# A change to a kernel

A Trainium2 kernel in raw Bass. Each change is traced through the code before it is run; then its result is given, and at the end why.

## The inputs

From the reference program:

~~~python
kernel_name = 'mk_gnn_preln_d4_gnn_r8_953ea3'
~~~

The reference program's inputs, by name, type and shape:

~~~text
x: float32 [12500, 16]
src: int32 [400000]
dst: int32 [400000]
edge_attr_8: float32 [400000, 8]
node_vec1: float32 [12500, 1]
L0_gnn_W1: float32 [16, 96]
L0_gnn_a_src1: float32 [3, 32]
L0_gnn_a_dst1: float32 [3, 32]
L0_gnn_b1: float32 [96]
L0_gnn_W2: float32 [96, 32]
L0_gnn_a_src2: float32 [1, 32]
L0_gnn_a_dst2: float32 [1, 32]
L0_gnn_b2: float32 [32]
L0_gnn_Wf: float32 [32, 16]
L0_gnn_bf: float32 [16]
L1_gnn_W1: float32 [64, 32]
L1_gnn_b1: float32 [64]
L1_gnn_W2: float32 [16, 64]
L1_gnn_b2: float32 [16]
L2_gnn_W_msg_tp: float32 [16, 8, 16]
L2_gnn_W_msg_lin: float32 [16, 16]
L2_gnn_W_upd_tp: float32 [16, 16, 16]
L2_gnn_W_upd_lin: float32 [16, 16]
L3_gnn_pre_w1: float32 [16, 256]
L3_gnn_pre_b1: float32 [256]
L3_gnn_pre_w2: float32 [256, 256]
L3_gnn_pre_b2: float32 [256]
L3_gnn_conv_w: float32 [256, 256]
L3_gnn_conv_b: float32 [256]
L3_gnn_post_w1: float32 [512, 256]
L3_gnn_post_b1: float32 [256]
L3_gnn_post_w2: float32 [256, 16]
L3_gnn_post_b2: float32 [16]
~~~

## The kernel

This version passes the check below. Parts that the changes do not touch are left out, as marked.

~~~python
from contextlib import ExitStack
import concourse.bass as bass
from concourse import mybir
F32 = mybir.dt.float32
I32 = mybir.dt.int32
BF16 = mybir.dt.bfloat16
ALU = mybir.AluOpType
ACT = mybir.ActivationFunctionType
AX = mybir.AxisListType
ds = bass.ds
P = 128
N = 12500
# ... lines 13 to 19 left out
SUB = 25
# ... lines 21 to 23 left out
HID = 256
SETS = 2
PER_SET = 5
assert EP * P == E and NCH * CH == EP
def bcast(ap, shape):
    return ap.to_broadcast(shape)
class Chain:
    def __init__(self, eng, sem, base=0):
        self.eng, self.sem, self.base, self.n = eng, sem, base, 0
    def __call__(self, ins):
        ins.then_inc(self.sem, 1)
        self.n += 1
        self.eng.wait_ge(self.sem, self.base + self.n)
def chunks(eng, count, peel, body, ring=2, tail=0):
    assert (count - peel - tail) % ring == 0
    for k in range(peel):
        body(k, k % ring)
    with eng.Fori(0, (count - peel - tail) // ring) as i:
        for j in range(ring):
            body(i * ring + (peel + j), (peel + j) % ring)
    for k in range(count - tail, count):
        body(k, k % ring)
def held(eng, *values):
    return [v if isinstance(v, int) else eng.snap(v) for v in values]
def first(k, n):
    return isinstance(k, int) and k < n
class Kernel:
# ... lines 51 to 57 left out
    def ps(self, name, shape, ctx):
        self.uid += 1
        return ctx.enter_context(self.nc.psum_tensor(f"{name}_{self.uid}", shape, F32))
    def sem(self, name, ctx):
        self.uid += 1
        s = ctx.enter_context(self.nc.semaphore(f"{name}_{self.uid}"))
        if s.num in self.sem_seen:
            self.sem_old.append(s)
        self.sem_seen.add(s.num)
        return s
# ... lines 68 to 78 left out
    def setup(self):
# ... lines 80 to 83 left out
        self.same = sb("same", [P, EP])
# ... lines 85 to 97 left out
        self.tail = sb("last_rows", [P, HID])
# ... lines 99 to 102 left out
        with ExitStack() as c:
# ... lines 104 to 112 left out
            pq = self.ps("bc", [P, 512], c)
            NB = EP // SUB
            samp = sb("samp", [P, NB], F32, c)
            samples = self.dram("samples", (P, NB))
            with self.block() as block:
# ... lines 118 to 146 left out
                def _(g):
                    g.memset(self.ident[:], 0.0).then_inc(s_pool, 1)
                    g.memset(self.lower[:], 1.0).then_inc(s_pool, 1)
                    g.iota(ioi[:], pattern=[[1, NT + 1]], base=0, channel_multiplier=NT).then_inc(s_pool, 1)
                    g.iota(pi[:], pattern=[[0, 1]], base=0, channel_multiplier=1).then_inc(s_pool, 1)
                    g.wait_ge(s_pool, 4)
                    g.affine_select(out=self.ident[:], in_=self.ident[:], compare_op=ALU.not_equal, fill=1.0,
                                    base=0, pattern=[[-1, P]], channel_multiplier=1).then_inc(s_pool, 1)
                    g.affine_select(out=self.lower[:], in_=self.lower[:], compare_op=ALU.is_gt, fill=0.0,
                                    base=0, pattern=[[-1, P]], channel_multiplier=1).then_inc(s_pool, 1)
                @block.vector
                def _(v):
# ... lines 159 to 163 left out
                    v.tensor_copy(samp[:], dstf[:, 0:EP:SUB]).then_inc(s_dve, 1)
                    v.tensor_copy(self.srcf[:], self.sidx[:])
                    v.tensor_copy(self.dst0_i[:], dsti[:, 0:1])
                    v.memset(self.same[:, 0:1], 0.0)
                    v.tensor_tensor(self.same[:, 1:EP], dstf[:, 1:EP], dstf[:, 0:EP - 1], ALU.is_equal)
# ... lines 169 to 187 left out
            g3 = sb("g3", [P, NT + 1, SUB], I32, c)
            tmp = sb("tmp", [P, NT], F32, c)
            pos = sb("pos", [P, NT], F32, c)
            s_v, s_i, s_g2u = (self.sem(x, c) for x in ("dve_chain", "indices", "samples_used"))
            s_g2, s_g3 = self.dsem("samples_in"), self.dsem("edges_in")
            with self.block() as block:
                @block.vector
                def _(v):
# ... lines 196 to 214 left out
                    for s in range(3):
# ... lines 216 to 219 left out
                        v.sem_inc(s_g2u, 1)
# ... lines 221 to 224 left out
                    g3f = cmp_[:].rearrange("p a b -> p (a b)")[:, 0:(NT + 1) * SUB].rearrange("p (a b) -> p a b", b=SUB)
                    w(v.tensor_tensor(g3f, g3[:], bcast(io[:].unsqueeze(2), [P, NT + 1, SUB]), ALU.is_lt))
                    w(v.tensor_reduce(rp[:], g3f, AX.X, ALU.add))
                    w(v.scalar_tensor_tensor(rp[:], blk_[:], float(SUB), rp[:], ALU.mult, ALU.add))
# ... lines 229 to 238 left out
                def _(g):
# ... lines 240 to 248 left out
                    rows = t["dst"].rearrange("(r c) -> r c", c=SUB)
# ... lines 250 to 252 left out
    def layer_norm(self):
        nc = self.nc
        with ExitStack() as c:
# ... lines 256 to 260 left out
            s_v, s_var, s_std = (self.sem(x, c) for x in ("dve_chain", "variance", "std"))
# ... lines 262 to 284 left out
    def linear(self, X, K, W, M, Y, bias=None, add=False):
# ... lines 286 to 288 left out
        assert groups * GT == NT
        with ExitStack() as c:
            pt = [self.ps(f"xT_ps{b}", [P, 2, 512], c) for b in range(2)]
            py = [self.ps(f"y_ps{b}", [P, 512], c) for b in range(2)]
# ... lines 293 to 295 left out
            s_t, s_c, s_y, s_o = (self.sem(x, c) for x in ("transposed", "copied", "product", "stored"))
            at = lambda b, i: pt[b][0:K, i // 4, (i % 4) * P:(i % 4 + 1) * P]
            loop = dict(peel=2, tail=2 - groups % 2)
            with self.block() as block:
                @block.gpsimd
                def _(pool):
                    def stage(g, b):
                        if not first(g, 2):
                            pool.wait_ge(s_t, g - 1)
                        pool.tensor_copy(xs[b][:], X[:, ds(g * GT, GT), 0:K]).then_inc(s_s, 1)
                    chunks(pool, groups, body=stage, **loop)
                @block.tensor
                def _(pe):
                    def turn(g, b):
                        pe.wait_ge(s_s, g + 1)
                        pe.sem_inc(s_p, 1)
                        if not first(g, 2):
                            pe.wait_ge(s_c, g - 1)
                            pe.sem_inc(s_p, 1)
                        for i in range(GT):
                            last = pe.transpose(at(b, i), xs[b][:, i, :], self.ident[:])
                        last.then_inc(s_t, 1)
                    def product(g, b):
                        if not (isinstance(g, int) and g == groups - 1):
                            turn(g + 1, 1 - b)
# ... lines 321 to 326 left out
                    turn(0, 0)
                    chunks(pe, groups, body=product, **loop)
                @block.scalar
                def _(a):
                    def copy(g, b):
# ... lines 332 to 335 left out
                        last = nc.scalar.activation(xT[b][0:K, 0:n4 * P], pt[b][0:K, 0, 0:n4 * P], ACT.Copy)
                        if GT > 4:
                            last = nc.scalar.activation(xT[b][0:K, 4 * P:GT * P], pt[b][0:K, 1, 0:(GT - 4) * P], ACT.Copy)
                        last.then_inc(s_c, 1)
                    chunks(a, groups, body=copy, **loop)
                @block.vector
                def _(v):
                    def store(g, b):
                        y = Y[:, ds(g * GT, GT), 0:M]
# ... lines 345 to 352 left out
                    chunks(v, groups, body=store, **loop)
# ... lines 354 to 371 left out
    def fixup(self, rows, W, tail, heads=0):
# ... lines 373 to 375 left out
        with ExitStack() as c:
            sb, ps, sem = (lambda n, s, d=F32: self.sb(n, s, d, c)), (lambda n, s: self.ps(n, s, c)), (lambda n: self.sem(n, c))
# ... lines 378 to 380 left out
            S = sb("sums", [P, 1 + P])
# ... lines 382 to 387 left out
            A = ps("transposed", [P, 4, P])
            B = ps("back", [P, 4, P])
            s_v, s_pe, s_vp, s_act, s_va = (sem(x) for x in (
                "dve_chain", "pe_done", "dve_for_pe", "exp_done", "dve_for_act"))
# ... lines 392 to 394 left out
            with self.block() as block:
# ... lines 396 to 408 left out
                def _(pe):
                    for n, (a, m) in enumerate(pieces):
                        pe.wait_ge(s_vp, 2 * n + 1)
                        last = pe.transpose(A[0:m, 0, :], tail[:, a:a + m], self.ident[:])
# ... lines 413 to 416 left out
                        last = pe.transpose(B[:, 0, 0:m], S[0:m, 1:1 + P], self.ident[0:m, 0:m])
# ... lines 418 to 430 left out
                def _(v):
# ... lines 432 to 435 left out
                    if heads:
# ... lines 437 to 439 left out
                        w(v.tensor_copy(heads_of(mx[:]), bcast(tail[:, W:R].unsqueeze(2), [P, heads, F])))
                    v.memset(M[:, 0:1], -BIG)
                    v.memset(S[:, 0:1], 0.0).then_inc(s_vp, 1)
                    for n, (a, m) in enumerate(pieces):
                        v.wait_ge(s_pe, 2 * n + 1)
                        if heads:
# ... lines 446 to 451 left out
                            w(v.tensor_tensor_scan(S[0:m, 1:1 + P], T[0:m, :], U[0:m, :], 0.0, ALU.mult, ALU.add))
                            w(v.tensor_tensor(T[0:m, :], M[0:m, 0:P], nc_[0:m, :], ALU.add))
                            w(v.tensor_scalar(M[0:m, 1:1 + P], T[0:m, :], -BIG, None, ALU.max))
                        else:
                            w(v.tensor_tensor_scan(S[0:m, 1:1 + P], self.flag[0:m, :], A[0:m, 0, :], 0.0, ALU.mult, ALU.add))
                        w(v.tensor_tensor(T[0:m, :], S[0:m, 0:P], self.cont[0:m, :], ALU.mult))
                        v.tensor_copy(S[0:m, 1:1 + P], T[0:m, :]).then_inc(s_vp, 1)
# ... lines 459 to 484 left out
    def gat_edges(self, tab, WT, heads, F, starts, rows, ad_col, histogram):
        nc = self.nc
        W = heads * (F + 1)
        R = W + heads
        with ExitStack() as c:
# ... lines 490 to 492 left out
            G = [sb(f"gathered{b}", [P, CH, WT]) for b in range(2)]
# ... lines 494 to 504 left out
            s_used, s_v, s_e, s_x, s_done, s_pass = (sem(x) for x in (
                "inputs_used", "dve_chain", "exponents_ready", "exp_done", "rows_ready", "pool_passed"))
# ... lines 507 to 510 left out
            if histogram:
# ... lines 512 to 519 left out
                hp = self.ps("histogram", [P, 512], c)
                s_io, s_oh, s_ohu = (sem(x) for x in ("iota", "onehots_ready", "onehots_used"))
                assert NT * P >= N and NT <= P
            with self.block() as block:
                @block.sync
                def _(sp):
                    def load(k, b):
                        at, used = held(sp, k * CH, k - 1)
                        if not first(k, 2):
                            sp.wait_ge(s_used, used)
                        sp.dma_start(IX[b][:], srcv[:, ds(at, CH)]).then_inc(s_ix[b], 16)
                        sp.dma_start(ST[b][:], stv[:, ds(at, CH), :]).then_inc(s_st[b], 16)
                    chunks(sp, NCH, 3, load)
                @block.gpsimd
                def _(g):
                    if histogram:
                        g.iota(ioi[:], pattern=[[1, P]], base=0, channel_multiplier=0).then_inc(s_io, 1)
                    g.indirect_dma_start(D0[:], None, tab, bass.IndirectOffsetOnAxis(ap=self.dst0_i[:], axis=0)).then_inc(s_d0, 16)
                    def gather(k, b):
                        g.wait_ge(s_ix[b], (k - b) * 8 + 16)
                        g.sem_inc(s_pass, 1)
                        for j in range(CH):
                            g.indirect_dma_start(G[b][:, j, :], None, tab, bass.IndirectOffsetOnAxis(
                                ap=IX[b][:, j:j + 1], axis=0)).then_inc(s_g[b], 16)
                    chunks(g, NCH, 3, gather)
                @block.vector
                def _(v):
                    w0 = Chain(v, s_v)
                    v.tensor_scalar(neg[:], self.same[:], 1.0, BIG, ALU.subtract, ALU.mult)
# ... lines 549 to 554 left out
                    K = [0]
# ... lines 556 to 570 left out
                    def compute(k, b):
                        w = Chain(v, s_v, w0.n + k * K[0] if not first(k, 1) else w0.n)
                        sm, ng = self.same[:, ds(k * CH, CH)], neg[:, ds(k * CH, CH)]
# ... lines 574 to 584 left out
                        w(v.tensor_tensor(AD_E(b), AD[b][:], G[b][:, :, 0:heads].rearrange("p c h -> p h c"), ALU.add))
# ... lines 586 to 599 left out
                        for h in range(heads):
                            w(v.tensor_tensor(PR[:], G[b][:, :, heads:heads + F].rearrange("p c f -> p f c"),
# ... lines 602 to 607 left out
                        v.tensor_copy(OUT[b][:, :, W:R], M[b][:, :, 1:1 + CH].rearrange("p h c -> p c h")).then_inc(s_done, 1)
                        v.sem_inc(s_used, 1)
                        if first(k, 1):
                            K[0] = w.n
                        assert w.n == K[0]
                    EE = sb("scores", [P, heads, CH])
                    AD_E = lambda b: EE[:]
                    chunks(v, NCH, 3, compute)
                    v.wait_ge(s_done, NCH)
                    v.tensor_copy(self.tail[:, 0:R], OUT[(NCH - 1) % 2][:, CH - 1, :])
                @block.scalar
                def _(a):
                    def exps(k, b):
                        at = k * CH if isinstance(k, int) else a.snap(k * CH)
                        a.wait_ge(s_e, k + 1)
                        nc.scalar.activation(X[:], X[:], ACT.Exp).then_inc(s_x, 1)
                        a.wait_ge(s_done, k + 1)
                        a.dma_start(outv[:, ds(at, CH), :], OUT[b][:]).then_inc(s_o[b], 16)
                    chunks(a, NCH, 3, exps)
                    for b in range(2):
                        a.wait_ge(s_o[b], 16 * ((NCH + 1 - b) // 2))
                if histogram:
                    @block.tensor
                    def _(pe):
                        def count(k, b):
# ... lines 633 to 641 left out
                        chunks(pe, NCH, 3, count)
# ... lines 643 to 664 left out
        self.fixup(rows, W, self.tail, heads)
    def gat_nodes(self, TN, heads, F, ad_col, rows, S):
        nc = self.nc
        W = heads * (F + 1)
        with ExitStack() as c:
# ... lines 670 to 675 left out
            s_v, s_a, s_x = (self.sem(n, c) for n in ("dve_chain", "exponents_ready", "exp_done"))
            with self.block() as block:
                @block.vector
                def _(v):
# ... lines 680 to 686 left out
                    for h in range(heads):
                        z, s = NE[:, :, h * (F + 1)], NE[:, :, h * (F + 1) + 1:(h + 1) * (F + 1)]
                        o = S[:, :, h * F:(h + 1) * F]
# ... lines 690 to 701 left out
    def selu(self, Y, W):
        nc = self.nc
        lam, alpha = 1.0507009873554805, 1.6732632423543772
        with ExitStack() as c:
            T = self.sb("negative_part", [P, NT, W], F32, c)
            s_v, s_a, s_x = (self.sem(n, c) for n in ("dve_chain", "negative_ready", "exp_done"))
# ... lines 708 to 720 left out
    def layer0(self):
        nc, t = self.nc, self.t
        F2 = 32
        with ExitStack() as c:
# ... lines 725 to 733 left out
            s_w, s_v, s_z = (self.sem(n, c) for n in ("weights_in", "dve_chain", "cleared"))
# ... lines 735 to 804 left out
    def scatter_buffers(self, c, find_first):
        sb, sem = (lambda n, s, d=F32: self.sb(n, s, d, c)), (lambda n: self.sem(n, c))
# ... lines 807 to 816 left out
            o.CNT = sb("earlier", [P, CH])
            o.DT = sb("row_change", [P, CH])
        o.row_ps = [self.ps(f"src_row{b}", [P, 512], c) for b in range(2)]
        o.sum_ps = self.ps("column_sum", [P, 2, 256], c)
        o.s_val, o.s_row, o.s_eq, o.s_sum, o.s_sv, o.s_ixs, o.s_chunk, o.s_pass = (sem(x) for x in (
            "edge_values_ready", "src_rows_ready", "equality_ready", "sums_ready", "sums_copied", "sum_rows_ready",
            "chunk_added", "pool_passed"))
        o.s_add = [self.dsem(f"added{s}") for s in range(SETS)]
        return o
    def scatter_pe(self, pe, o, k):
# ... lines 827 to 837 left out
        for q in range(o.groups):
# ... lines 839 to 847 left out
            last.then_inc(o.s_sum, 1)
            if q + 2 < o.groups:
                rows(q + 2)
    def scatter_dve(self, v, w, o, k, b):
        for q in range(o.groups):
            n = min(4, CH - 4 * q)
            v.wait_ge(o.s_row, k * o.groups + (q + 1))
            if not first(k, 1) or q >= 2:
                v.wait_ge(o.s_sum, k * o.groups + (q - 1))
# ... lines 857 to 864 left out
        if o.find_first:
# ... lines 866 to 869 left out
            w(v.tensor_copy(self.sidx[:, ds(k * CH, CH)], o.IXS[b][:]))
            v.sem_inc(o.s_ixs, 1)
        else:
            v.tensor_copy(o.IXS[b][:], self.sidx[:, ds(k * CH, CH)]).then_inc(o.s_ixs, 1)
    def scatter_act(self, a, o, k, b):
        if not first(k, 2):
            a.wait_ge(o.s_chunk, k - 1)
        for q in range(o.groups):
            n = min(4, CH - 4 * q)
            a.wait_ge(o.s_sum, k * o.groups + (q + 1))
            self.nc.scalar.activation(o.SV[b][:, 4 * q:4 * q + n, :], o.sum_ps[:, q % 2, 0:n * D].rearrange("p (a b) -> p a b", b=D),
                                      ACT.Copy).then_inc(o.s_sv, 1)
    def scatter_pool(self, g, o, k, b):
        g.wait_ge(o.s_ixs, k + 1)
        rounds = CH // PER_SET
        assert rounds % 2 == 1 and SETS == 2
        for q in range(rounds):
            s = (b + q) % SETS
            g.wait_ge(o.s_sv, k * o.groups + -(-(q + 1) * PER_SET // 4))
            g.sem_inc(o.s_pass, 1)
            if not first(k, 1) or q >= SETS:
                g.wait_ge(o.s_add[s], k * (rounds * 8 * PER_SET) + (q - s) * 8 * PER_SET)
                g.sem_inc(o.s_pass, 1)
            if q == 1 and not first(k, 1):
                g.sem_inc(o.s_chunk, 1)
# ... lines 895 to 931 left out
    def layer1(self):
        nc, t = self.nc, self.t
        HD = 64
        W = D + 1
        with ExitStack() as c:
# ... lines 937 to 944 left out
            with ExitStack() as c2:
# ... lines 946 to 949 left out
                s_w, s_v, s_z, s_a, s_x = (self.sem(n, c2) for n in ("weights_in", "dve_chain", "cleared", "degree_ready", "root_ready"))
# ... lines 951 to 995 left out
            with ExitStack() as c2:
# ... lines 997 to 1000 left out
                s_v = self.sem("dve_chain", c2)
# ... lines 1002 to 1010 left out
    def sheaf_edges(self, rows, W1z, W2b, b1, b2):
        nc = self.nc
        W = D + 1
        SG = 8
        CP = 16 * SG
        with ExitStack() as c:
            sb, sem = (lambda n, s, d=F32: self.sb(n, s, d, c)), (lambda n: self.sem(n, c))
            IX = [sb(f"src_index{b}", [P, CH], I32) for b in range(2)]
            G = [sb(f"gathered{b}", [P, CH, W]) for b in range(2)]
# ... lines 1020 to 1035 left out
            tp = self.ps("xyT_ps", [P, 512], c)
            pre = [self.ps(f"hidden_ps{b}", [P, 512], c) for b in range(2)]
            vp = [self.ps(f"vectors_ps{b}", [P, 512], c) for b in range(2)]
# ... lines 1039 to 1042 left out
            (s_used, s_v, s_xy, s_t, s_xt, s_pre, s_r, s_vm, s_vc, s_done, s_pass, s_stu) = (sem(x) for x in (
                "inputs_used", "dve_chain", "src_dst_ready", "transposed", "transposed_copied", "hidden_ready",
                "hidden_copied", "hidden_used", "vectors_copied", "rows_ready",
                "pool_passed", "starts_used"))
# ... lines 1047 to 1051 left out
            with self.block() as block:
                @block.sync
                def _(sp):
                    def load(k, b):
                        at, before, last = held(sp, k * CH, k - 1, k * 1)
                        if not first(k, 2):
                            sp.wait_ge(s_used, before)
                        sp.dma_start(IX[b][:], srcv[:, ds(at, CH)]).then_inc(s_ix[b], 16)
                        if not first(k, 1):
                            sp.wait_ge(s_stu, last)
                        sp.dma_start(ST[:], stv[:, ds(at, CH), :]).then_inc(s_st, 16)
                    chunks(sp, NCH, 3, load)
                @block.gpsimd
                def _(g):
                    g.indirect_dma_start(D0[:], None, self.tab17, bass.IndirectOffsetOnAxis(ap=self.dst0_i[:], axis=0)).then_inc(s_d0, 16)
                    def gather(k, b):
                        g.wait_ge(s_ix[b], (k - b) * 8 + 16)
                        g.sem_inc(s_pass, 1)
                        for j in range(CH):
                            g.indirect_dma_start(G[b][:, j, :], None, self.tab17, bass.IndirectOffsetOnAxis(
# ... lines 1072 to 1074 left out
                    chunks(g, NCH, 3, gather)
# ... lines 1076 to 1078 left out
                def _(pe):
# ... lines 1080 to 1107 left out
                    chunks(pe, NCH, 3, products)
                @block.scalar
                def _(a):
                    def step(k, b):
                        at = k * CH if isinstance(k, int) else a.snap(k * CH)
                        for q in range(SG):
# ... lines 1114 to 1116 left out
                            nc.scalar.activation(XT[:], tp[:], ACT.Copy).then_inc(s_xt, 1)
# ... lines 1118 to 1124 left out
                        a.wait_ge(s_done, k + 1)
                        a.dma_start(outv[:, ds(at, CH), :], OUT[b][:]).then_inc(s_o[b], 16)
                    chunks(a, NCH, 3, step)
# ... lines 1128 to 1130 left out
                def _(v):
# ... lines 1132 to 1136 left out
                    K = [0]
                    def compute(k, b):
                        w = Chain(v, s_v, w0.n + k * K[0] if not first(k, 1) else w0.n)
                        sm = self.same[:, ds(k * CH, CH)]
# ... lines 1141 to 1154 left out
                        v.tensor_copy(srcc[:], self.srcf[:, ds(k * CH, CH)])
                        v.tensor_copy(XY[:, 0:CH, 0:D], G[b][:, :, 1:W]).then_inc(s_xy, 1)
                        w(v.tensor_copy(SN[:], G[b][:, :, 0]))
                        v.sem_inc(s_used, 1)
# ... lines 1159 to 1182 left out
                        if not first(k, 1):
                            v.wait_ge(o.s_sum, k * o.groups)
                        w(v.tensor_tensor(o.VAL[:], Q[:, :, 0:D], bcast(DD[b][:].unsqueeze(2), [P, CH, D]), ALU.mult))
                        v.sem_inc(o.s_val, 1)
# ... lines 1187 to 1192 left out
                        v.sem_inc(s_done, 1)
# ... lines 1194 to 1196 left out
                        assert w.n == K[0]
                    chunks(v, NCH, 3, compute)
                    v.tensor_copy(self.tail[:, 0:D], OUT[(NCH - 1) % 2][:, CH - 1, :])
        self.fixup(rows, D, self.tail)
    def layer2(self):
        nc, t = self.nc, self.t
        NE_ = 8
        W = D + 1
        with ExitStack() as c:
# ... lines 1206 to 1210 left out
            with ExitStack() as c2:
                T17 = self.sb("T17", [P, NT, W], F32, c2)
                s_w, s_v = (self.sem(n, c2) for n in ("weights_in", "dve_chain"))
# ... lines 1214 to 1232 left out
            with ExitStack() as c2:
# ... lines 1234 to 1236 left out
                U = self.sb("update", [P, NT, D], F32, c2)
# ... lines 1238 to 1255 left out
                s_v = self.sem("dve_chain", c2)
# ... lines 1257 to 1262 left out
    def message_edges(self, Wm, NE_):
        nc = self.nc
        W = D + 1
        norm = (D * NE_) ** -0.5
        with ExitStack() as c:
# ... lines 1268 to 1277 left out
            tp = [self.ps(f"outerT_ps{b}", [P, 512], c) for b in range(2)]
            mp = [self.ps(f"message_ps{b}", [P, 512], c) for b in range(2)]
            s_in = [sem(f"inputs_in{b}") for b in range(2)]
            s_used, s_v, s_pm, s_t, s_pt, s_m, s_ms, o.s_src = (sem(x) for x in (
                "inputs_used", "dve_chain", "outer_ready", "transposed", "transposed_copied", "message_ready",
# ... lines 1283 to 1288 left out
            with self.block() as block:
                @block.sync
                def _(sp):
                    def load(k, b):
                        at, used = held(sp, k * CH, k - 1)
                        if not first(k, 2):
                            sp.wait_ge(s_used, used)
                        sp.dma_start(ST[b][:], stv[:, ds(at, CH), :]).then_inc(s_in[b], 16)
                        sp.dma_start(EA[b][:], eav[:, ds(at, CH), :]).then_inc(s_in[b], 16)
                    chunks(sp, NCH, 3, load)
                @block.gpsimd
                def _(g):
                    g.indirect_dma_start(D0[:], None, self.tab17, bass.IndirectOffsetOnAxis(ap=self.dst0_i[:], axis=0)).then_inc(s_d0, 16)
                    chunks(g, NCH, 3, lambda k, b: self.scatter_pool(g, o, k, b))
                @block.tensor
                def _(pe):
# ... lines 1305 to 1322 left out
                    def sums(k, q):
# ... lines 1324 to 1331 left out
                        last.then_inc(o.s_sum, 1)
# ... lines 1333 to 1349 left out
                    chunks(pe, NCH, 3, products)
                @block.scalar
                def _(a):
                    def silu(k, q):
                        n = min(4, CH - 4 * q)
                        a.wait_ge(s_m, k * GR + (q + 1))
                        if q == 0 and not first(k, 1):
                            a.wait_ge(o.s_sum, k * GR)
# ... lines 1358 to 1360 left out
                    def sums_out(k, q, b):
# ... lines 1362 to 1364 left out
                        a.wait_ge(o.s_sum, k * GR + (q + 1))
                        nc.scalar.activation(o.SV[b][:, 4 * q:4 * q + n, :], o.sum_ps[:, q % 2, 0:n * D].rearrange("p (a b) -> p a b", b=D),
                                             ACT.Copy).then_inc(o.s_sv, 1)
                    def step(k, b):
                        for s in range(GR + LAG):
                            if s < GR:
# ... lines 1371 to 1374 left out
                                nc.scalar.activation(PT[s % 2][:, 0:n * P], tp[s % 2][:, 0:n * P], ACT.Copy).then_inc(s_pt, 1)
# ... lines 1376 to 1379 left out
                    chunks(a, NCH, 3, step)
                @block.vector
                def _(v):
                    w0 = Chain(v, s_v)
                    w0(v.memset(XF[1][:], 0.0))
                    K = [0]
                    def compute(k, b):
                        w = Chain(v, s_v, w0.n + k * K[0] if not first(k, 1) else w0.n)
                        sm = self.same[:, ds(k * CH, CH)]
# ... lines 1389 to 1393 left out
                        else:
                            v.wait_ge(o.s_sum, k * GR)
                            w(v.tensor_copy(srcc[:], self.srcf[:, ds(k * CH, CH)]))
                        if first(k, 1):
                            v.tensor_copy(srcc[:], self.srcf[:, ds(k * CH, CH)])
                        if not first(k, 2):
                            v.wait_ge(o.s_chunk, k - 1)
                        v.tensor_copy(o.IXS[b][:], self.sidx[:, ds(k * CH, CH)]).then_inc(o.s_ixs, 1)
# ... lines 1402 to 1404 left out
                        v.sem_inc(o.s_src, 1)
                        for q in range(GR):
# ... lines 1407 to 1412 left out
                            if not first(k, 1) or q >= o.nq:
                                v.wait_ge(o.s_sum, k * GR + (q - o.nq + 1))
# ... lines 1415 to 1417 left out
                        v.sem_inc(s_used, 1)
                        if first(k, 1):
                            K[0] = w.n
                        assert w.n == K[0]
                    chunks(v, NCH, 3, compute)
    def layer3(self):
        nc, t = self.nc, self.t
        with ExitStack() as c:
            sb = lambda n, s: self.sb(n, s, F32, c)
            self.qtab = self.dram("message_table", (NP, HID))
            self.hidden = self.dram("hidden", (NT // 2, P, 2 * 2 * P))
            rows = [self.dram(f"message_rows{h}", (E + 1, HID // 2)) for h in range(2)]
            b = {n: sb(n, [P, 2]) for n in ("pre_b1", "pre_b2", "post_b1")}
            rowb = {"conv_b": sb("conv_b", [1, HID]), "post_b2": sb("post_b2", [1, D])}
# ... lines 1432 to 1451 left out
    def message_table(self, b, rowb, ones):
        nc, t = self.nc, self.t
        groups = NT // 2
        with ExitStack() as c:
            sb, sem, ps = (lambda n, s: self.sb(n, s, F32, c)), (lambda n: self.sem(n, c)), (lambda n: self.ps(n, [P, 2, 2 * P], c))
            w1 = sb("pre_w1", [D, HID])
            w2 = sb("pre_w2", [P, 2, HID])
            wc = sb("conv_w", [P, 2, HID])
# ... lines 1460 to 1463 left out
            q = [sb(f"messages{i}", [P, 2, HID]) for i in range(2)]
            p0, p1, p2, p3 = (ps(f"ps{i}") for i in range(4))
# ... lines 1466 to 1468 left out
            s_sp = sem("sp_passed")
# ... lines 1470 to 1474 left out
            with self.block() as block:
                @block.sync
                def _(sp):
                    for dst, src in ((w1[:], t["L3_gnn_pre_w1"]), (w2[:], halves(t["L3_gnn_pre_w2"])), (wc[:], halves(t["L3_gnn_conv_w"]))):
                        sp.dma_start(dst, src).then_inc(s_w, 16)
                    def store(g, i):
                        at, at2, n_a2, n_q = held(sp, g * 1, g * 2, 2 * g + 2, g + 1)
                        sp.wait_ge(s_a2, n_a2)
                        sp.sem_inc(s_sp, 1)
                        sp.dma_start(hidv[:, ds(at, 1), :], a2[i][:].rearrange("p m n -> p (m n)").unsqueeze(1)).then_inc(s_ho[i], 16)
                        sp.wait_ge(s_q, n_q)
                        sp.sem_inc(s_sp, 1)
                        sp.dma_start(tabv[:, ds(at2, 2), :], q[i][:]).then_inc(s_qo[i], 16)
                    chunks(sp, groups, 3, store)
                    for i in range(2):
                        n = (groups + 1 - i) // 2
                        sp.wait_ge(s_ho[i], 16 * n)
                        sp.wait_ge(s_qo[i], 16 * n)
                @block.gpsimd
                def _(pool):
                    def stage(g, i):
                        if not first(g, 2):
                            pool.wait_ge(s_t, g - 1)
                        pool.tensor_copy(xs[i][:], self.H[:, ds(g * 2, 2), :]).then_inc(s_s, 1)
                    chunks(pool, groups, 3, stage)
                @block.tensor
                def _(pe):
                    pe.wait_ge(s_w, 48)
                    def turn(g, i):
                        pe.wait_ge(s_s, g + 1)
                        if not first(g, 1):
                            pe.wait_ge(s_h, g)
                        pe.sem_inc(s_p, 1)
                        for j in range(2):
                            last = pe.transpose(p0[0:D, 0, j * P:(j + 1) * P], xs[i][:, j, :], self.ident[:])
                        last.then_inc(s_t, 1)
                    def one(g):
                        pe.wait_ge(s_h, g + 1)
                        if not first(g, 1):
                            pe.wait_ge(s_a1, 2 * g)
                        for m in range(2):
                            last = pe.matmul(p1[:, m, :], w1[:, m * P:(m + 1) * P], hT[:], start=True, stop=True)
                        last.then_inc(s_1, 1)
                    def product(g, i):
                        more = not (isinstance(g, int) and g == groups - 1)
                        if more:
                            turn(g + 1, 1 - i)
                        pe.wait_ge(s_a1, 2 * g + 2)
                        if not first(g, 1):
                            pe.wait_ge(s_a2, 2 * g)
                        for m in range(2):
                            for k in range(2):
                                last = pe.matmul(p2[:, m, :], w2[:, k, m * P:(m + 1) * P], a1[:, k, :], start=k == 0, stop=k == 1)
                        last.then_inc(s_2, 1)
                        if more:
                            one(g + 1)
                        pe.wait_ge(s_a2, 2 * g + 2)
                        if not first(g, 1):
                            pe.wait_ge(s_q, g)
                        for j in range(2):
                            for k in range(2):
                                pe.matmul(p3[:, j, :], a2[i][:, k, j * P:(j + 1) * P], wc[:, k, :], start=k == 0, stop=False)
                            last = pe.matmul(p3[:, j, :], ones[:], rowb["conv_b"][:], start=False, stop=True)
                        last.then_inc(s_3, 1)
                    turn(0, 0)
                    one(0)
                    chunks(pe, groups, 2, product, tail=1)
                @block.scalar
                def _(a):
                    def copy(g, i):
                        a.wait_ge(s_t, g + 1)
                        if not first(g, 1):
                            a.wait_ge(s_1, g)
                        nc.scalar.activation(hT[:], p0[0:D, 0, :], ACT.Copy).then_inc(s_h, 1)
                        a.wait_ge(s_1, g + 1)
                        if not first(g, 1):
                            a.wait_ge(s_2, g)
                        for m in range(2):
                            nc.scalar.activation(a1[:, m, :], p1[:, m, :], ACT.Relu, bias=b["pre_b1"][:, m:m + 1]).then_inc(s_a1, 1)
                    chunks(a, groups, 3, copy)
                @block.vector
                def _(v):
                    def evac(g, i):
                        v.wait_ge(s_2, g + 1)
                        if not first(g, 2):
                            v.wait_ge(s_ho[i], (g - i) * 8)
                            v.wait_ge(s_3, g - 1)
                        for m in range(2):
                            v.tensor_scalar(a2[i][:, m, :], p2[:, m, :], b["pre_b2"][:, m:m + 1], None, ALU.add).then_inc(s_a2, 1)
                        v.wait_ge(s_3, g + 1)
                        if not first(g, 2):
                            v.wait_ge(s_qo[i], (g - i) * 8)
                        v.tensor_scalar(q[i][:], p3[:], 0.0, None, ALU.max).then_inc(s_q, 1)
                    chunks(v, groups, 3, evac)
# ... lines 1569 to 1585 stand in the diff
            turn = lambda k, b, per: (k // RING + 1) * per if isinstance(k, int) else k * (per // RING) + (per - b * (per // RING))
            with self.block() as block:
# ... lines 1588 to 1598 stand in the diff
                @block.gpsimd
                def _(g):
                    def gather(k, b):
                        g.wait_ge(s_ix[b], turn(k, b, 16))
                        g.sem_inc(s_pass, 1)
                        for j in range(SUB):
                            g.indirect_dma_start(G[b][:, j, :], None, self.qtab, bass.IndirectOffsetOnAxis(
                                ap=IX[b][:, j:j + 1], axis=0)).then_inc(s_g[b], 16)
# ... lines 1607 to 1637 stand in the diff
                    for b in range(RING):
                        a.wait_ge(s_o[b], 32 * ((count - b + RING - 1) // RING))
        for h in range(2):
            self.fixup(rows[h], HALF, self.tail[:, h * HALF:(h + 1) * HALF])
    def output(self, b, rowb, ones, pw2, rows):
        nc, t = self.nc, self.t
        groups = NT // 2
        with ExitStack() as c:
            sb, sem, ps = (lambda n, s, d=F32: self.sb(n, s, d, c)), (lambda n: self.sem(n, c)), (lambda n: self.ps(n, [P, 2, 2 * P], c))
            w1 = sb("post_w1", [P, 4, HID])
            EI = [sb(f"end_index{i}", [P, 2], I32) for i in range(2)]
            AG = [sb(f"sums{i}", [P, 2, HID]) for i in range(2)]
            HD = [sb(f"hidden{i}", [P, 2, 2 * P]) for i in range(2)]
            aT = sb("sumsT", [P, 2, 2 * P])
            z = sb("hidden3", [P, 2, 2 * P])
            th = [sb(f"tanh{i}", [P, 2, D]) for i in range(2)]
            p0, p1, p2 = (ps(f"ps{i}") for i in range(3))
            s_w, s_ei, s_t, s_aT, s_1, s_z, s_2, s_th, s_x, s_out, s_p = (sem(n) for n in (
                "weights_in", "end_index_staged", "transposed", "sumsT_copied", "hidden_ready", "hidden3_ready", "output_ready",
                "tanh_done", "residual_done", "output_out", "passed"))
            s_sp = sem("sp_passed")
            s_hd = [sem(f"hidden_in{i}") for i in range(2)]
            s_g = [self.dsem(f"sums_in{i}") for i in range(2)]
            hidv = self.hidden.rearrange("g p x -> p g x")
            with self.block() as block:
                @block.sync
                def _(sp):
                    sp.dma_start(w1[:], t["L3_gnn_post_w1"].rearrange("(k p) m -> p k m", p=P)).then_inc(s_w, 16)
                    def load(g, i):
                        at, used = held(sp, g * 1, g - 1)
                        if not first(g, 2):
                            sp.wait_ge(s_1, used)
                            sp.sem_inc(s_sp, 1)
                        sp.dma_start(HD[i][:].rearrange("p m n -> p (m n)").unsqueeze(1), hidv[:, ds(at, 1), :]).then_inc(s_hd[i], 16)
                    chunks(sp, groups, 3, load)
                    sp.wait_ge(s_x, groups)
                    sp.dma_start(self.out[0:FULL * NT, :].rearrange("(p t) d -> p t d", t=NT), self.X[0:FULL, :, :]).then_inc(s_out, 16)
                    sp.dma_start(self.out[FULL * NT:N, :].rearrange("(p t) d -> p t d", p=1), self.X[FULL:FULL + 1, 0:REST, :]).then_inc(s_out, 16)
                    sp.wait_ge(s_out, 32)
                @block.gpsimd
                def _(pool):
                    def gather(g, i):
                        if not first(g, 2):
                            pool.wait_ge(s_t, g - 1)
                            pool.wait_ge(s_g[i], (g - i) * 32)
                        pool.tensor_copy(EI[i][:], self.end_i[:, ds(g * 2, 2)]).then_inc(s_ei, 1)
                        pool.wait_ge(s_ei, g + 1)
                        pool.sem_inc(s_p, 1)
                        for j in range(2):
                            for h in range(2):
                                pool.indirect_dma_start(AG[i][:, j, h * P:(h + 1) * P], None, rows[h], bass.IndirectOffsetOnAxis(
                                    ap=EI[i][:, j:j + 1], axis=0)).then_inc(s_g[i], 16)
                    chunks(pool, groups, 3, gather)
                @block.tensor
                def _(pe):
                    pe.wait_ge(s_w, 16)
                    def turn(g, i):
                        pe.wait_ge(s_g[i], (g - i) * 32 + 64)
                        if not first(g, 1):
                            pe.wait_ge(s_aT, g)
                        for h in range(2):
                            for j in range(2):
                                last = pe.transpose(p0[:, h, j * P:(j + 1) * P], AG[i][:, j, h * P:(h + 1) * P], self.ident[:])
                        last.then_inc(s_t, 1)
                    def product(g, i):
                        pe.wait_ge(s_aT, g + 1)
                        pe.wait_ge(s_hd[i], (g - i) * 8 + 16)
                        if not first(g, 1):
                            pe.wait_ge(s_z, 2 * g)
                        for m in range(2):
                            for k in range(4):
                                src = HD[i][:, k, :] if k < 2 else aT[:, k - 2, :]
                                last = pe.matmul(p1[:, m, :], w1[:, k, m * P:(m + 1) * P], src, start=k == 0, stop=k == 3)
                        last.then_inc(s_1, 1)
                        if not (isinstance(g, int) and g == groups - 1):
                            turn(g + 1, 1 - i)
                        pe.wait_ge(s_z, 2 * g + 2)
                        if not first(g, 1):
                            pe.wait_ge(s_th, g)
                        for j in range(2):
# ... lines 1718 to 1721 left out
                    turn(0, 0)
                    chunks(pe, groups, 2, product, tail=1)
                @block.scalar
                def _(a):
                    def copy(g):
# ... lines 1727 to 1729 left out
                        nc.scalar.activation(aT[:], p0[:], ACT.Copy).then_inc(s_aT, 1)
# ... lines 1731 to 1743 left out
                    chunks(a, groups, 2, act, tail=1)
                @block.vector
                def _(v):
                    def add(g, i):
                        v.wait_ge(s_th, g + 1)
                        x = self.X[:, ds(g * 2, 2), :]
                        v.tensor_tensor(x, x, th[i][:], ALU.add).then_inc(s_x, 1)
                    chunks(v, groups, 3, add)
# ... lines 1752 to 1778 left out
~~~

## The check

Each version is built for the chip and then run in the instruction-level simulator with its race detector on. The run must end, and the outputs must be finite and agree with the reference within bounds. A version can fail by a data race, a semaphore race, a deadlock, NaN or inf, wrong values, a read of memory that it has not written, or a refusal by the build. The simulator fills memory that was never written with NaN and refuses most reads of bytes that still belong to an earlier tile.

## Change 1, to the kernel above

~~~diff
--- before.py
+++ after.py
@@ -1569,17 +1569,21 @@
     def message_sums(self, rows):
         nc = self.nc
         RING = 4
+        HALF = HID // 2
+        SLOTS = 10
         count = EP // SUB
-        HALF = HID // 2
+        assert (RING * SUB) % SLOTS == 0
         with ExitStack() as c:
             sb, sem = (lambda n, s, d=F32: self.sb(n, s, d, c)), (lambda n: self.sem(n, c))
             IX = [sb(f"src_index{b}", [P, SUB], I32) for b in range(RING)]
             G = [sb(f"gathered{b}", [P, SUB, HID]) for b in range(RING)]
             SM = [sb(f"same{b}", [P, SUB]) for b in range(RING)]
+            S = self.ps("running_sums", [P, SLOTS, HID], c)
             s_ix = [sem(f"index_in{b}") for b in range(RING)]
             s_o = [sem(f"rows_out{b}") for b in range(RING)]
             s_g = [self.dsem(f"gathered{b}") for b in range(RING)]
-            s_v, s_done, s_pass, s_sp = sem("dve_chain"), sem("rows_ready"), sem("pool_passed"), sem("sp_passed")
+            s_sm, s_sum, s_copied, s_pass, s_sp = (sem(n) for n in (
+                "same_ready", "sum_ready", "sum_copied", "pool_passed", "sp_passed"))
             srcv = self.t["src"].rearrange("(p c) -> p c", p=P)
             outv = [r[0:E, :].rearrange("(p c) w -> p c w", p=P) for r in rows]
             peel = RING + count % RING
@@ -1588,11 +1592,9 @@
                 @block.sync
                 def _(sp):
                     def load(k, b):
-                        at, stored, done = held(sp, k * SUB, turn(k, b, 32) - 32, k - (RING - 2))
+                        at, stored = held(sp, k * SUB, turn(k, b, 32) - 32)
                         if not first(k, RING):
                             sp.wait_ge(s_o[b], stored)
-                            sp.sem_inc(s_sp, 1)
-                            sp.wait_ge(s_done, done)
                             sp.sem_inc(s_sp, 1)
                         sp.dma_start(IX[b][:], srcv[:, ds(at, SUB)]).then_inc(s_ix[b], 16)
                     chunks(sp, count, peel, load, RING)
@@ -1607,31 +1609,32 @@
                     chunks(g, count, peel, gather, RING)
                 @block.vector
                 def _(v):
-                    def scan(k, b):
+                    def add(k, b):
                         v.wait_ge(s_g[b], turn(k, b, 16 * SUB))
-                        base = k * (2 * SUB + 1)
-                        if not first(k, 1):
-                            v.wait_ge(s_v, base)
-                        v.tensor_copy(SM[b][:], self.same[:, ds(k * SUB, SUB)]).then_inc(s_v, 1)
+                        base = k * SUB
+                        v.tensor_copy(SM[b][:], self.same[:, ds(k * SUB, SUB)]).then_inc(s_sm, 1)
+                        v.wait_ge(s_sm, k + 1)
                         for j in range(SUB):
-                            for h in range(2):
-                                cut = slice(h * HALF, (h + 1) * HALF)
-                                before = G[b][:, j - 1, cut] if j else G[(b - 1) % RING][:, SUB - 1, cut]
-                                if first(k, 1) and j == 0:
-                                    v.tensor_copy(G[b][:, 0, cut], G[b][:, 0, cut]).then_inc(s_v, 1)
-                                    continue
-                                v.wait_ge(s_v, base + (2 * j + h if j else 1))
-                                v.scalar_tensor_tensor(G[b][:, j, cut], before, SM[b][:, j:j + 1], G[b][:, j, cut],
-                                                       ALU.mult, ALU.add).then_inc(s_v, 1)
-                        v.wait_ge(s_v, base + (2 * SUB + 1))
-                        v.sem_inc(s_done, 1)
-                    chunks(v, count, peel, scan, RING)
-                    v.tensor_copy(self.tail[:], G[(count - 1) % RING][:, SUB - 1, :])
+                            n = b * SUB + j
+                            if not first(k, 1) or j >= SLOTS:
+                                v.wait_ge(s_copied, base + (j - SLOTS + 1))
+                            if first(k, 1) and j == 0:
+                                v.tensor_copy(S[:, 0, :], G[b][:, 0, :]).then_inc(s_sum, 1)
+                                continue
+                            v.wait_ge(s_sum, base + j)
+                            v.scalar_tensor_tensor(S[:, n % SLOTS, :], S[:, (n - 1) % SLOTS, :], SM[b][:, j:j + 1], G[b][:, j, :],
+                                                   ALU.mult, ALU.add).then_inc(s_sum, 1)
+                    chunks(v, count, peel, add, RING)
+                    v.wait_ge(s_sum, count * SUB)
+                    v.tensor_copy(self.tail[:], S[:, (count * SUB - 1) % SLOTS, :])
                 @block.scalar
                 def _(a):
                     def store(k, b):
                         at = k * SUB if isinstance(k, int) else a.snap(k * SUB)
-                        a.wait_ge(s_done, k + 1)
+                        for j in range(SUB):
+                            a.wait_ge(s_sum, k * SUB + (j + 1))
+                            nc.scalar.activation(G[b][:, j, :], S[:, (b * SUB + j) % SLOTS, :], ACT.Copy).then_inc(s_copied, 1)
+                        a.wait_ge(s_copied, k * SUB + SUB)
                         for h in range(2):
                             a.dma_start(outv[h][:, ds(at, SUB), :], G[b][:, :, h * HALF:(h + 1) * HALF]).then_inc(s_o[b], 16)
                     chunks(a, count, peel, store, RING)
~~~

### Trace

1. The diff, hunk by hunk.
- Hunk 1: adds `SLOTS = 10` and `assert (RING * SUB) % SLOTS == 0`; adds the PSUM tensor `S` of shape `[P, SLOTS, HID]` fp32; drops `s_v` and `s_done`; adds `s_sm`, `s_sum`, `s_copied`.
- Hunk 2: the sync engine's `load` loses `sp.wait_ge(s_done, done)` and one `sem_inc(s_sp, 1)`; the wait on `s_o[b]` stays. Touches `IX[b]` and, through the gather, `G[b]`.
- Hunk 3, vector: `scan` becomes `add`; the running sum moves from `G[b]` to `S[:, n % SLOTS, :]`, with waits on `s_sm`, `s_copied`, `s_sum`; `self.tail` is read from `S`.
- Hunk 3, scalar: `store` copies each slot of `S` into `G[b][:, j, :]`, increments `s_copied`, waits for it, then starts the two DMAs.

2. PSUM space and layout. A slot is 256 × 4 = 1024 bytes per partition; ten slots are 10240 bytes of 16384. No printed line keeps another PSUM tensor open here: those of `message_table` close with its `ExitStack`. The assert gives 100 % 10 = 0. The Trainium skill, "PSUM — Partial Sum Buffer", gives banks of 2 KiB per partition. From a bank-aligned start, slots 0 and 1 share one bank, 2 and 3 the next, then 4/5, 6/7, 8/9. From a start 1024 bytes off, the pairs would be 1/2, 3/4 and so on. Either way neighbouring slots share banks.

3. Are the operands legal? `scalar_tensor_tensor(S[..n..], S[..n-1..], SM[b][:, j:j + 1], G[b][:, j, :])` has one tensor input in PSUM, one in SBUF, and a pointer scalar in SBUF. The output is fp32 in PSUM. The same page allows VectorE one PSUM tensor input and 4-byte writes, and lets ScalarE read PSUM. `S` is reached by no DMA and no GpSimd instruction; the DMAs read `G[b]`. Nothing here is refused.

4. Slot index against the loop. Let row r = k·25 + j. The slot used is `(b * SUB + j) % 10` with b = k % 4. Since 100 is a multiple of 10, this equals r % 10. Chunk 0: slots 0..9, 0..9, 0..4. Chunk 1, j = 0: n = 25, slot 5, reading slot 4 (row 24). Chunk 4, b = 0, j = 0: n = 0, `(n - 1) % SLOTS` = 9, row 99's slot. Last row: `(count * SUB - 1) % SLOTS` equals r % 10 as well. The first write is `tensor_copy(S[:, 0, :], G[b][:, 0, :])`, and each later row reads the slot just written, so no unwritten PSUM is read.

5. Vector chain. Row r increments `s_sum` to r + 1; row r waits `s_sum >= base + j` = r, the completion of row r − 1. Row 1 waits 1, row 25 waits 25, the tail waits `count * SUB`. `SM[b]` is written, increments `s_sm`, and the engine waits `k + 1` before the first use as a scalar. Its rewrite in chunk k follows the wait `s_sum >= 25(k-1) + 24` of chunk k − 1, which covers every reader of chunk k − 4. These waits hold.

6. Slot reuse. Row r overwrites the slot of row r − 10 and waits `s_copied >= base + (j - SLOTS + 1)` = r − 9, the count after the copy of row r − 10. Row 10 waits 1, row 25 waits 16. The vector reader of that slot, row r − 9, is covered by the `s_sum` chain. Byte-wise reuse is closed.

7. Do ScalarE and VectorE meet in one bank? The scalar engine runs `a.wait_ge(s_sum, k * SUB + (j + 1))`, then reads slot r % 10. The vector engine's row r + 1 runs `v.wait_ge(s_sum, base + j)` with the same value r + 1, plus `s_copied >= r - 8`, which concerns only the copy of row r − 9.
- r = 0: `s_sum` reaches 1. The scalar engine reads slot 0, bytes 0..1023, all 128 partitions. Vector row 1 (k = 0, j = 1 < SLOTS) has no `s_copied` wait; it reads slot 0 and writes slot 1, bytes 1024..2047.
- r = 1: the scalar engine reads slot 1 while row 2 reads slot 1 and writes slot 2.
- r = 50: copy of slot 0 against row 51, which waits `s_copied >= 42` only.
Both engines are released by one increment, and no line makes either wait for the other's access. The PSUM page states that two engines on one bank and quadrant at once raise `PSUM_COLLISION`, at the same bytes or at disjoint columns, a ScalarE read against a VectorE read included. At r = 0 the scalar read of slot 0 is unordered against the vector write of slot 1 in the same bank, and on every row both engines read the same slot, whatever the start address. This is a PSUM bank conflict present from the first pair of rows.

8. The scalar write to `G[b][:, j, :]`. It follows `s_sum >= r + 1`, so row r's read of those bytes is complete, and the gather had landed by `s_g[b]`. The DMAs follow `s_copied >= k * SUB + SUB`, the last copy's completion. Ordered.

9. The removed `s_done` wait. In the old code it covered the read of `G[(b - 1) % RING][:, SUB - 1, cut]` by the next chunk: `k - 2` meant scans up to k − 3 were done. The carry now lies in `S`, so chunk k − 3 no longer reads `G[b]`. For k = 4, b = 0: `stored` = 2·32 − 32 = 32, both stores of chunk 0 complete; these follow all copies, adds and gathers of chunk 0. The gather waits `s_ix[b]`, so `IX[b]` and `G[b]` are rewritten safely. `s_sp` has no printed waiter.

10. Deadlock? Vector row r needs copy r − 10; copy r needs row r; the load of chunk k needs the stores of chunk k − 4, which need only chunk k − 4. Every dependency points to an earlier row, so the run can advance.

11. Values and tail. The recurrence `S[n] = S[n-1] * same + G` matches the old one over the full 256 columns. The tail's read of the last slot waits only on `s_sum`, as does the scalar engine's last copy of that slot, a second and later instance of step 7's conflict.

12. Weighing. Space, legality, indices, reuse and the removed wait all close. The fault of step 7 is structural: the accesses are unordered on every schedule, first at the copy of slot 0 against row 1. The remaining doubt is whether the race detector treats ScalarE and VectorE accesses by bank; the Trainium skill does not say, but the check lists bank conflicts as data races. The forecast is a data race in the first bank of `S`.

Verdict before the run: it fails with a data race (chance of passing: 12 in 100).

### Result

The version failed with a data race.

~~~text
PsumBankConflict: PSUM bank conflict (core 0): Activation READ(running_sums_615) and the earlier DVE WRITE(running_sums_615) both use PSUM bank 0, partitions 0-31, and nothing orders them: the earlier instruction is DVE instruction #10882 and engine Activation is only synchronized with DVE instructions through #10881.
Prior Instruction I-34380 : DVE TensorScalarPtr wait:S[sum_ready_629]>=1 out=[dt.float32@running_sums_615_set+256:[[2560, 128], [1, 256]]] in=[dt.float32@running_sums_615_set:[[2560, 128], [1, 256]], dt.float32@same0_611_set+1:[[25, 128], [1, 1]], dt.float32@gathered0_607_set+256:[[6400, 128], [1, 256]]] op0=AluOpType.mult reverse0=False op1=AluOpType.add reverse1=False apply_transpose=False is_tensor_scalar_addr=False is_scalar_tensor_tensor=True is_tensor_tensor_scan=False negate_second_output=False  update:S[sum_ready_629]++1
Current Instruction I-35394 : ACT Activation wait:S[sum_ready_629]>=1 out=[dt.float32@gathered0_607_set:[[6400, 128], [1, 256]]] in=[dt.float32@running_sums_615_set:[[2560, 128], [1, 256]], 0, 1, 0] func=ActivationFunctionType.Copy  update:S[sum_copied_630]++1
~~~

## Trying a fix

Step 7's conflict: ACT I-35394 reads slot 0 in bank 0 while DVE I-34380, #10882, writes slot 1 (`+256`), both released by `sum_ready_629>=1`. A repair can hold each copy until DVE has left that bank, tail read included, and each bank's reuse until both its copies are done.

~~~diff
--- before.py
+++ after.py
@@ -1618,5 +1618,5 @@
                             n = b * SUB + j
                             if not first(k, 1) or j >= SLOTS:
-                                v.wait_ge(s_copied, base + (j - SLOTS + 1))
+                                v.wait_ge(s_copied, base + (j - SLOTS + 2))
                             if first(k, 1) and j == 0:
                                 v.tensor_copy(S[:, 0, :], G[b][:, 0, :]).then_inc(s_sum, 1)
@@ -1627,5 +1627,7 @@
                     chunks(v, count, peel, add, RING)
                     v.wait_ge(s_sum, count * SUB)
-                    v.tensor_copy(self.tail[:], S[:, (count * SUB - 1) % SLOTS, :])
+                    v.tensor_copy(self.tail[:], S[:, (count * SUB - 1) % SLOTS, :]).then_inc(s_sum, 1)
+                    v.wait_ge(s_sum, count * SUB + 1)
+                    v.sem_inc(s_sum, 1)
                 @block.scalar
                 def _(a):
@@ -1633,5 +1635,5 @@
                         at = k * SUB if isinstance(k, int) else a.snap(k * SUB)
                         for j in range(SUB):
-                            a.wait_ge(s_sum, k * SUB + (j + 1))
+                            a.wait_ge(s_sum, k * SUB + (j + 3))
                             nc.scalar.activation(G[b][:, j, :], S[:, (b * SUB + j) % SLOTS, :], ACT.Copy).then_inc(s_copied, 1)
                         a.wait_ge(s_copied, k * SUB + SUB)
~~~

Copy r now waits for rows r + 1 and r + 2, so both slots of its bank are written and read. Row r waits for copy r - 9, so a reused bank is fully copied. The last two copies need counts R + 1 and R + 2, R being the row total; the tail copy and `sem_inc` supply them. Row r needs copy r - 9, which needs row r - 7: no cycle. The pairing needs a bank-aligned start, which the message's bank 0 for both slots supports. A hidden fault elsewhere is the main risk. Chance of passing: 88 in 100.

The patched version passed the check.

The run bears out the added waits and shows no second fault; the patched version was not run on a chip. The waits are the same for every row, so they also hold for the pairs 1/2, 3/4 and so on: the patch does not depend on the bank-aligned start, and the pass does not confirm it. It cures the fault: sums stay in PSUM. Each copy waits for two rows more, and each row from row 10 on for one copy more. With slots 0 and 1 in one bank, for an odd row r the order is wider than needed: its copy needs row r + 1 alone, and its write no fresh `s_copied` wait. No hunk was tested alone, so the `sem_inc` and the reuse wait are not proven separately.

## Why change 1 failed

The rule is in the Trainium skill, "PSUM — Partial Sum Buffer": two engines may not use one bank × quadrant at the same time, even at disjoint columns. Before the change the sums lay in SBUF, in `G[b]`, and ScalarE only started their DMAs after `s_done`, so no bank was shared. A chip would be harmed where the accesses overlap: that page reports `PSUM_COLLISION` and mostly wrong data for colliding readers, while a write that collided only with a read landed intact (not run).

The trace in hindsight. Step 7 decided it and holds: it named the pair that the message reports. A clause of step 12 is false: it says that the check lists bank conflicts as data races, but the printed check names a data race and no bank conflict. Step 12's doubt is settled: the detector checks ScalarE against VectorE by bank and partitions. Step 2 rested on left-out lines of `layer3` for PSUM space and left the start of `S` open; the message places slots 0 and 1 in one bank. Step 6 closed reuse by bytes only: row 10 writes slot 0 after `s_copied >= 1`, unordered against the copy of slot 1 in that bank. So step 12 is also wrong to say that reuse closes: it closes by bytes, not by bank. Step 11 named the tail's read as a later instance. Neither was reported by a run; the patched version orders both.

To carry over. When a ring of slots moves into PSUM and a second engine drains it, map slots to 2 KiB banks and check that any two accesses by the two engines to one bank × quadrant are ordered, one way or the other. Here that is done by making each drain wait for the producer's last read or write of that bank, and each re-entry for the drain of the whole bank.
